# PSUM bank placement and ordering of the final MoE combine: first chunk split over two banks, last chunk's accumulator reusing one of them

A Trainium2 kernel in raw Bass, reviewed for correctness before it was run.

## The reference

~~~python
import numpy as np
import jax
import jax.numpy as jnp
def _softmax(x, axis=-1):
    return jax.nn.softmax(x, axis=axis)
def _gelu(x):
    return jax.nn.gelu(x, approximate=True)
def _silu(x):
    return jax.nn.silu(x)
def _sigmoid(x):
    return jax.nn.sigmoid(x)
def _layernorm(x, axis=-1, eps=1e-05):
    m = jnp.mean(x, axis=axis, keepdims=True)
    v = jnp.var(x, axis=axis, keepdims=True)
    return (x - m) / jnp.sqrt(v + eps)
def _scatter_add(tgt, idx, src, axis=0):
    return tgt.at[idx].add(src)
def _segment_sum(src, seg, n):
    return jax.ops.segment_sum(src, seg, n)
kernel_name = 'mk_seq_postln_d1_jaxref_r8_bd0da1'
def setup_inputs(seed: int=0):
    np.random.seed(seed)
    _w = jnp.asarray
    def _L0_attn_setup():
        import jax, jax.numpy as jnp
        import numpy as np
        B, T, D, H = (4, 256, 128, 16)
        HD = D // H
        EPS = 1e-05
        NEG = 10000000000.0
        key = jax.random.key(seed)
        k1, k2, k3 = jax.random.split(key, 3)
        return {'target': jax.random.normal(k1, (B, T, D), dtype=jnp.float32), 'w_qkv': jax.random.normal(k2, (D, 3 * D), dtype=jnp.float32) * 0.02, 'w_proj': jax.random.normal(k3, (D, D), dtype=jnp.float32) * (0.02 / np.sqrt(24.0)), 'b_proj': jnp.zeros((D,), dtype=jnp.float32), 'ln_gamma': jnp.ones((D,), dtype=jnp.float32), 'ln_beta': jnp.zeros((D,), dtype=jnp.float32)}
    _L0_attn_in = _L0_attn_setup()
    def _L0_ffn_setup():
        import jax, jax.numpy as jnp
        import numpy as np
        B, S, D, E, F = (2, 128, 128, 14, 256)
        key = jax.random.key(seed)
        k0, k1, k2, k3 = jax.random.split(key, 4)
        h = jax.random.normal(k0, (B, S, D), jnp.float32)
        gate_w = jax.random.normal(k1, (E, D), jnp.float32) * 0.02
        w1 = jax.random.normal(k2, (E, D, F), jnp.float32) * (1.0 / np.sqrt(D).astype(np.float32))
        b1 = jnp.zeros((E, F), jnp.float32)
        w2 = jax.random.normal(k3, (E, F, D), jnp.float32) * (1.0 / np.sqrt(F).astype(np.float32))
        b2 = jnp.zeros((E, D), jnp.float32)
        return {'h': h, 'gate_w': gate_w, 'w1': w1, 'b1': b1, 'w2': w2, 'b2': b2}
    _L0_ffn_in = _L0_ffn_setup()
    _d = {'L0_attn_target': _L0_attn_in['target'], 'L0_attn_w_qkv': _L0_attn_in['w_qkv'], 'L0_attn_w_proj': _L0_attn_in['w_proj'], 'L0_attn_b_proj': _L0_attn_in['b_proj'], 'L0_attn_ln_gamma': _L0_attn_in['ln_gamma'], 'L0_attn_ln_beta': _L0_attn_in['ln_beta'], 'L0_ffn_gate_w': _L0_ffn_in['gate_w'], 'L0_ffn_w1': _L0_ffn_in['w1'], 'L0_ffn_b1': _L0_ffn_in['b1'], 'L0_ffn_w2': _L0_ffn_in['w2'], 'L0_ffn_b2': _L0_ffn_in['b2']}
    _x0 = _d['L0_attn_target']
    _d['L0_attn_target'] = jax.random.normal(jax.random.fold_in(jax.random.key(seed), 1), (16, 256, 128), dtype=_x0.dtype)
    del _x0
    return _d
def reference(L0_attn_target, L0_attn_w_qkv, L0_attn_w_proj, L0_attn_b_proj, L0_attn_ln_gamma, L0_attn_ln_beta, L0_ffn_gate_w, L0_ffn_w1, L0_ffn_b1, L0_ffn_w2, L0_ffn_b2):
    def _L0_attn_ref(target, w_qkv, w_proj, b_proj, ln_gamma, ln_beta):
        import jax, jax.numpy as jnp
        import numpy as np
        B, T, D, H = (4, 256, 128, 16)
        HD = D // H
        EPS = 1e-05
        NEG = 10000000000.0
        b, t, d = target.shape
        resid = target
        qkv = target @ w_qkv
        q, k, v = jnp.split(qkv, 3, axis=-1)
        q = q.reshape(b, t, H, HD).transpose(0, 2, 1, 3)
        k = k.reshape(b, t, H, HD).transpose(0, 2, 1, 3)
        v = v.reshape(b, t, H, HD).transpose(0, 2, 1, 3)
        scores = jnp.einsum('bhqd,bhkd->bhqk', q, k) * (1.0 / np.sqrt(HD))
        causal = (jnp.arange(t)[:, None] >= jnp.arange(t)[None, :]).astype(scores.dtype)
        scores = scores * causal - (1.0 - causal) * NEG
        attn = jax.nn.softmax(scores, axis=-1)
        out = jnp.einsum('bhqk,bhkd->bhqd', attn, v)
        out = out.transpose(0, 2, 1, 3).reshape(b, t, d)
        proj = out @ w_proj + b_proj
        x = proj + resid
        mu = jnp.mean(x, axis=-1, keepdims=True)
        var = jnp.var(x, axis=-1, keepdims=True)
        return (x - mu) * jax.lax.rsqrt(var + EPS) * ln_gamma + ln_beta
    def _L0_ffn_ref(h, gate_w, w1, b1, w2, b2):
        import jax, jax.numpy as jnp
        import numpy as np
        B, S, D, E, F = (2, 128, 128, 14, 256)
        Bb, Ss, Dd = h.shape
        x = h.reshape(Bb * Ss, Dd)
        logits = x @ gate_w.T
        probs = jax.nn.softmax(logits, axis=-1)
        top2_p, top2_i = jax.lax.top_k(probs, 2)
        w = top2_p / jnp.maximum(top2_p.sum(-1, keepdims=True), 1e-10)
        hh = jnp.einsum('nd,edf->nef', x, w1) + b1
        hh = jax.nn.gelu(hh, approximate=False)
        all_out = jnp.einsum('nef,efd->ned', hh, w2) + b2
        n = jnp.arange(x.shape[0])
        out0 = all_out[n, top2_i[:, 0]]
        out1 = all_out[n, top2_i[:, 1]]
        moe_out = w[:, 0:1] * out0 + w[:, 1:2] * out1
        result = jnp.clip(x + moe_out, -100.0, 100.0).reshape(Bb, Ss, Dd)
        return result
    x = L0_attn_target
    x = _layernorm(x + _L0_attn_ref(x, L0_attn_w_qkv, L0_attn_w_proj, L0_attn_b_proj, L0_attn_ln_gamma, L0_attn_ln_beta), axis=-1)
    x = _layernorm(x + _L0_ffn_ref(x, L0_ffn_gate_w, L0_ffn_w1, L0_ffn_b1, L0_ffn_w2, L0_ffn_b2), axis=-1)
    return x
_drawn_inputs = setup_inputs
def setup_inputs(seed=0):
    import zlib
    import numpy as np
    out = dict(_drawn_inputs(seed))
    spreads = {'L0_attn_b_proj': (0.0, 0.1),
     'L0_attn_ln_gamma': (1.0, 0.2),
     'L0_attn_ln_beta': (0.0, 0.1),
     'L0_ffn_b1': (0.0, 0.349),
     'L0_ffn_b2': (0.0, 0.1)}
    factors = {'L0_attn_w_qkv': 8.0, 'L0_attn_w_proj': 8.0}
    for name, (base, spread) in spreads.items():
        noise = np.random.default_rng([zlib.crc32(name.encode()), seed]).standard_normal(out[name].shape)
        drawn = base * np.exp(spread * noise) if base else spread * noise
        out[name] = jnp.asarray(drawn.astype(out[name].dtype))
    for name, factor in factors.items():
        out[name] = (out[name] * factor).astype(out[name].dtype)
    return out
~~~

## The kernel before

This version failed with a data race:

~~~text
PsumBankConflict: PSUM bank conflict (core 0): DVE READ(G) and the earlier PE WRITE(G) both use PSUM bank 7, partitions 0-31, and nothing orders them: the earlier instruction is PE instruction #3019 and engine DVE is only synchronized with PE instructions through #3015. Two engines may not access one 2048-byte PSUM bank within the same 32-partition quadrant at the same time, reads included and whether or not their bytes overlap (here partitions 0-127 on PE and 0-127 on DVE): the bank is one single-ported RAM per partition and the hardware does not arbitrate. On trn2 the NEFF runs to completion and NRT reports TRAINIUM_NC_ERROR_TYPE_PSUM_COLLISION (NRT_EXEC_COMPLETED_WITH_ERR, code 1004), a colliding read can return corrupted data and a colliding Activation or DVE write is mostly dropped; measured for every pairing of a PE write, an Activation read or write and a DVE read or write in one block, clean across quadrants and across banks. Order the two with a semaphore wait, or put them on different banks. (neuron-cc's scheduler fences such pairs, in a pass concourse does not run; Tile serializes the accesses to each PSUM bank.)
Prior Instruction I-11930 :  PE Matmult out=[dt.float32@G_set+384:[[512, 128], [1, 128]]] in=[dt.float32@k_stack_set+384:[[4096, 128], [1, 128]], dt.float32@diag_set+896:[[8192, 128], [1, 128]]] start_tensor_calc=False stop_tensor_calc=True tile_size=(128, 128) tile_position=(0, 0)  update:S[acc_done]++1
[cut]
~~~

Parts that the change does not touch are left out, as marked.

~~~python
from contextlib import ExitStack
import concourse.bass as bass
from concourse import mybir
F32 = mybir.dt.float32
BF16 = mybir.dt.bfloat16
U32 = mybir.dt.uint32
I32 = mybir.dt.int32
ALU = mybir.AluOpType
ACT = mybir.ActivationFunctionType
X = mybir.AxisListType.X
P = 128
H = 16
EPS = 1e-5
NEG = -1e30
def after(eng, sem, count):
    if not isinstance(count, int) or count > 0:
        eng.wait_ge(sem, count)
def transformer_layer(nc, x, w_qkv, w_proj, b_proj, ln_gamma, ln_beta, gate_w, w1, b1, w2, b2, out):
    B, T, D = x.shape
    E, _, F = w1.shape
    HD = D // H
    SCALE = float(HD) ** -0.5
    TT = T // P
    NT = B * TT
    FC = F // P
    NP = H // 2
    TILE = P // 2
    SHIFT = 6
    R = 4
    assert D == P and T == 2 * P and H * HD == P
    N = B * T
    REGION = N + P
    ROW = D + 1
    XR = 6
    TILES = -(-(2 * N // P + E - 1) // XR) * XR
    PIECES = 8
    PIECE = P // PIECES
    assert E * PIECES <= P
    HR = 3
    YR = 10
    EXPERT_BITS = 4
    BLOCK_BITS = 10
# ... lines 43 to 51 left out
    sorted_rows = nc.dram_tensor("sorted_rows", (E * REGION + P, ROW), F32, kind="Internal").ap()
    results = nc.dram_tensor("results", (2 * N, D), F32, kind="Internal").ap()
    x_tiles = x.rearrange("b (i p) d -> b p i d", p=P)
    out_chunks = out.rearrange("(c b) (i p) d -> c p (b i) d", b=2, p=P)
    with ExitStack() as ctx:
        def sb(name, shape, dt=F32):
            return ctx.enter_context(nc.sbuf_tensor(name, shape, dt))
        def ps(name, shape, dt=F32):
            return ctx.enter_context(nc.psum_tensor(name, shape, dt))
        def sem(name):
            return ctx.enter_context(nc.semaphore(name))
# ... lines 63 to 79 left out
        beta_all = sb("beta_all", [P, D])
        AT_B1, AT_B2, AT_W2, SIZE = F, F + FC, F + FC + D, F + FC + D + F
        experts = sb("experts", [P, E * SIZE])
        earlier = sb("earlier", [P, P], BF16)
# ... lines 84 to 95 left out
        xres = sb("xres", [P, R, TT, D])
        diag = sb("diag", [P, 2 * NT, P])
        flat = diag[:, :, :].rearrange("p n q -> p (n q)")
        v_aug = flat[:, 0:R * TT * H * 32].rearrange("p (r i h c) -> p r i h c", r=R, i=TT, h=H)
        xT = flat[:, R * TT * H * 32:R * TT * H * 32 + R * T].rearrange("p (r q) -> p r q", r=R)
# ... lines 101 to 132 left out
        x2 = sb("x2", [P, R, 2, TT, ROW])
        x2_all = sb("x2_all", [P, B, TT * D])
        x2T = sb("x2T", [P, R, T])
        top_i = sb("top_i", [P, TT, 8], U32)
# ... lines 137 to 147 left out
        tiles_end = sb("tiles_end", [P, E])
        ended = sb("ended", [P, E])
        skip = sb("skip", [P, E])
        skipped = sb("skipped", [P, E])
        n_ended = sb("n_ended", [P, 1])
        n_skipped = sb("n_skipped", [P, 1])
        tile_f = sb("tile_f", [P, 2])
        expert_part = sb("expert_part", [1, TILES])
        block_part = sb("block_part", [1, TILES])
        expert_sum = sb("expert_sum", [1, TILES // XR])
        block_sum = sb("block_sum", [1, TILES // 2])
        expert_word = sb("expert_word", [1, TILES // XR], I32)
        block_word = sb("block_word", [1, TILES // 2], I32)
        CH = 2 * TT
        NCH = NT // CH
        diff = sb("diff", [P, NT])
        exp2 = sb("exp2", [P, NT])
        esum = sb("esum", [P, NT])
        wgt = sb("wgt", [P, NT, 2])
        assert PIECE <= XR + YR
        tile_rows = sb("tile_rows", [P, XR + YR, ROW])
        rows = tile_rows[:, 0:XR]
        y_rows = tile_rows[:, XR:XR + YR]
        pad = tile_rows[:, 0:PIECE]
        rows_t = sb("rows_t", [P, HR, P])
        expert_now = probs[:, :, :].rearrange("p n q -> p (n q)")[:, 0:XR * SIZE].rearrange("p (s n) -> p s n", s=XR)
        hT = sb("hT", [P, HR, FC, P])
        got = [stack[:, :, :, :].rearrange("p r h q -> p (r h q)").bitcast(F32)[:, 0:NT * D].rearrange(
            "p (i d) -> p i d", d=D) for stack in (q_stack, k_stack)]
        late = probs[:, :, :].rearrange("p n q -> p (n q)")
        OUT = 4
        clipped = late[:, 0:2 * CH * D].rearrange("p (c i d) -> p c i d", c=2, d=D)
        fin = late[:, 2 * CH * D:(2 + OUT) * CH * D].rearrange("p (c i d) -> p c i d", c=OUT, d=D)
        minus_mean = sb("minus_mean", [P, 2, CH])
        stats3 = sb("stats3", [P, CH, 6])
        moments3 = sb("moments3", [P, CH, 2])
        var_eps3 = sb("var_eps3", [P, 2, CH])
        neg_mean3 = sb("neg_mean3", [P, 2, CH])
        rstd3 = sb("rstd3", [P, 2, CH])
        S = [ps(f"S{i}", [P, 1024]) for i in range(2)]
        M_both = ps("M", [P, 1024])
        M = [M_both[:, 512 * i:512 * i + 512] for i in range(2)]
        O = ps("O", [P, 512])
        G = ps("G", [P, 512])
        M1_bf = M[1][:, :].bitcast(BF16)
        acc = [G, O, *(S[i // 2][:, (i % 2) * 512:(i % 2) * 512 + CH * D] for i in range(4)), *M]
        hidden = [S[i // FC][:, (i % FC) * 512:(i % FC) * 512 + P] for i in range(2 * FC)]
        wqk_in = sem("wqk_in")
        weights_in = sem("weights_in")
        experts_in = sem("experts_in")
        consts = sem("consts")
        masks = sem("masks")
        folded = sem("folded")
        consts_v = sem("consts_v")
        warmed = sem("warmed")
        consts_p = sem("consts_p")
        shift_consts = sem("shift_consts")
        keys_zeroed = [sem(f"keys_zeroed{i}") for i in range(R)]
        queries_zeroed = [sem(f"queries_zeroed{i}") for i in range(R)]
        gate_turned = sem("gate_turned")
        x_in = [sem(f"x_in{i}") for i in range(R)]
        xres_in = [sem(f"xres_in{i}") for i in range(R)]
        stacked = [sem(f"stacked{i}") for i in range(R)]
        shifted = sem("shifted")
        xT_ready = sem("xT_ready")
        xT_copied = sem("xT_copied")
        qk_ready = sem("qk_ready")
        h_split = sem("h_split")
        rest_left = sem("rest_left")
        m_split = sem("m_split")
        l_split = sem("l_split")
        v_ready = sem("v_ready")
        v_copied = sem("v_copied")
        m_ready = sem("m_ready")
        m_reduced = sem("m_reduced")
        shift_hi = sem("shift_hi")
        shift_made = sem("shift_made")
        shift_turned = sem("shift_turned")
        shift_copied = sem("shift_copied")
        s_ready = sem("s_ready")
        exp_done = sem("exp_done")
        masked = sem("masked")
        pv_done = sem("pv_done")
        o_copied = sem("o_copied")
        o_turned = sem("o_turned")
        inverted = sem("inverted")
        o_normed = sem("o_normed")
        on_turned = sem("on_turned")
        on_copied = sem("on_copied")
        proj_ready = sem("proj_ready")
        residuals = sem("residuals")
# ... lines 239 to 280 left out
        rows_turned = sem("rows_turned")
        rows_copied = sem("rows_copied")
        expert_ready = sem("expert_ready")
        got_in = [sem(f"got_in{i}") for i in range(NCH)]
        minus_mean_done = sem("minus_mean_done")
        acc_done = sem("acc_done")
        diag_done = sem("diag_done")
        clipped_done = sem("clipped_done")
        x3_done = sem("x3_done")
        x3_last = sem("x3_last")
# ... lines 291 to 296 left out
        h_ready = sem("h_ready")
        gelu_done = sem("gelu_done")
        y_biased = sem("y_biased")
        layer2_done = sem("layer2_done")
        moe_aggr = sem("moe_aggr")
# ... lines 302 to 304 left out
        out_sent = [sem(f"out_sent{i}") for i in range(OUT)]
        first_in = sem("first_in")
        def run(eng, body):
            for t in range(B + 6):
                body(t, t % R, t // R)
        def run_tiles(eng, body):
            for s in range(TILES + 5):
                body(s, s % XR, s // XR)
        def x3(c, i):
            return x2_all[:, 2 * c + i // TT, (i % TT) * D:(i % TT) * D + D]
        def run_chunks(eng, *stages):
            def body(c, half):
# ... lines 317 to 321 left out
        M_UNITS = [(1, 0, 2), (1, 2, 2), (0, 0, 4), (1, 4, 2), (1, 6, 2), (0, 4, 4)]
        NM = len(M_UNITS)
        assert NP == 8
        SELECTED = (3, 4, 5, 6)
# ... lines 326 to 349 left out
        def _(sp):
# ... lines 351 to 356 left out
            for to, row in ((bproj_all, b_proj), (gamma_all, ln_gamma), (beta_all, ln_beta)):
                sp.dma_start(to[:, :], row.rearrange("(o d) -> o d", o=1).broadcast_to([P, D])).then_inc(weights_in, 16)
            def load_experts(t):
                by_expert = experts[:, :].rearrange("p (e n) -> p e n", e=E)
# ... lines 361 to 365 left out
                with nc.allow_non_contiguous_dma(reason="small"):
                    for to, part in {4: [w1_part], 5: w2_parts, 6: [b2_part, *b1_parts]}[t]:
                        sp.dma_start(to, part).then_inc(experts_in, 16)
            def body(t, r, lap):
                if t + 1 >= R and on(t + 1):
# ... lines 371 to 409 left out
                if t == B + 4:
                    sp.wait_ge(iotas, 6)
                    sp.dma_start(sorted_rows[bass.ds(E * REGION, P)], pad[:, 0]).then_inc(padded, 16)
            run(sp, body)
            sp.wait_ge(words_done, 2)
            blocks = [0]
            def load_rows(s, q, turn):
                if is_tile(s):
# ... lines 418 to 427 left out
                    wait_apart(sp, rows_turned, s - XR + 1, ids_copied)
                    sp.dma_start(rows[:, q], sorted_rows[bass.ds(n * P, P)]).then_inc(rows_in[q], 16)
            run_tiles(sp, load_rows)
            for q in range(YR):
                sp.wait_ge(sent[q], 16 * len(range(q, TILES, YR)))
            by_chunk = results.rearrange("(k p c i) d -> c k p i d", k=2, p=P, i=CH)
            for c in range(NCH):
                if c >= 2:
                    sp.wait_ge(got_in[c - 2], 32)
                if c == 0:
                    for k in range(2):
                        sp.dma_start(got[k][:, 0:TT], by_chunk[c, k, :, 0:TT]).then_inc(first_in, 16)
                    for k in range(2):
                        sp.dma_start(got[k][:, TT:CH], by_chunk[c, k, :, TT:CH]).then_inc(got_in[c], 16)
                else:
                    for k in range(2):
                        sp.dma_start(got[k][:, bass.ts(c, CH)], by_chunk[c, k]).then_inc(got_in[c], 16)
            def store(c, half):
                wait_apart(sp, fin_done, c + 1 if c < NCH - 1 else NCH + 1)
                sp.dma_start(out_chunks[c], fin[:, c % OUT]).then_inc(out_sent[c % OUT], 16)
            run_chunks(sp, (4, store))
            for i in range(OUT):
                sp.wait_ge(out_sent[i], 16 * len(range(i, NCH, OUT)))
        @block.gpsimd
        def _(pool):
            pool.memset(ident[:, :], 0.0).then_inc(consts, 1)
            pool.memset(minus_half[:, :], -0.5).then_inc(consts, 1)
            pool.wait_ge(consts, 2)
            pool.affine_select(out=ident[:, :], in_=ident[:, :], compare_op=ALU.not_equal, fill=1.0, base=0,
                               pattern=[[-1, P]], channel_multiplier=1).then_inc(consts, 1)
            pool.wait_ge(consts, 3)
            pool.tensor_copy(ident_bf[:, :], ident[:, :]).then_inc(consts, 1)
            pool.memset(zeroed(k_stack[:, 0]), 0).then_inc(keys_zeroed[0], 1)
            pool.memset(shift_ones[:, :], 1.0).then_inc(shift_consts, 1)
# ... lines 462 to 551 left out
            def send(s, q, turn):
                if is_tile(s - 5):
                    slot = (s - 5) % YR
                    pool.wait_ge(y_biased, s - 4)
                    pool.indirect_dma_start(results, bass.IndirectOffsetOnAxis(ap=y_rows[:, slot, D:ROW].bitcast(U32), axis=0),
                                            y_rows[:, slot, 0:D], None, bounds_check=2 * N - 1, oob_is_err=False).then_inc(sent[slot], 16)
            run_tiles(pool, send)
            def add_up(c, half):
                residual = x2_all[:, bass.ts(c, 2), :].rearrange("p b (i d) -> p (b i) d", d=D)
                first = 0
                if c == 0:
                    pool.wait_ge(clipped_done, 1)
                    pool.tensor_tensor(residual[:, 0:TT], clipped[:, half, 0:TT], residual[:, 0:TT], ALU.add)
                    first = TT
                end = CH - 1 if c < NCH - 1 else TT
                pool.wait_ge(clipped_done, c + 2)
                pool.tensor_tensor(residual[:, first:end], clipped[:, half, first:end], residual[:, first:end], ALU.add).then_inc(x3_done, 1)
            def invert(c, half):
                after(pool, fin_done, c - 1)
# ... lines 571 to 577 left out
        def _(act):
            act.wait_ge(consts, 4)
            act.activation(warm[:, :], minus_half[:, 0:1], ACT.Exp).then_inc(warmed, 1)
            def body(t, r, lap):
                for u in range(NP):
# ... lines 583 to 641 left out
                    if u == 7 and on(t - 5):
                        act.wait_ge(x2_done, t - 4)
                        act.copy(x2[:, (r - 5) % R, 1, :, 0:D], x2[:, (r - 5) % R, 0, :, 0:D]).then_inc(x2_twice, 1)
                        act.copy(x2_all[:, t - 5].rearrange("p (i d) -> p i d", i=TT), x2[:, (r - 5) % R, 0, :, 0:D]).then_inc(x2_kept, 1)
                    if u == 7 and on(t - 3):
                        act.wait_ge(pv_done, 4 * (t - 3) + 2)
# ... lines 648 to 652 left out
            def layers(s, q, turn):
                if is_tile(s):
                    act.wait_ge(rows_turned, s + 1)
                    after(act, h_ready, FC * (s - HR + 1))
                    act.copy(rows_t[:, s % HR], (G, O)[s % 2][:, 0:P]).then_inc(rows_copied, 1)
                if is_tile(s - 2):
                    after(act, layer2_done, s - 2 - HR + 1)
                    for f in range(FC):
                        act.wait_ge(h_ready, FC * (s - 2) + f + 1)
                        act.activation(hT[:, (s - 2) % HR, f], hidden[s % 2 * FC + f], ACT.Gelu,
                                       bias=expert_now[:, (s - 2) % XR, AT_B1 + f:AT_B1 + f + 1]).then_inc(gelu_done, 1)
                n = s - XR
                if n == 0:
# ... lines 666 to 670 left out
                if 0 <= n < 2 * NT:
                    act.activation(diag[:, n], ident[:, :], ACT.Copy, scale=wgt[:, n // 2, n % 2:n % 2 + 1]).then_inc(diag_done, 1)
            run_tiles(act, layers)
            def finish(c, half):
# ... lines 675 to 686 left out
        def _(dve):
# ... lines 688 to 740 left out
            def body(t, r, lap):
# ... lines 742 to 752 left out
                def reduce(i):
# ... lines 754 to 759 left out
                    dve.tensor_reduce(row_max[:, (r - 2) % R, :, g0:g0 + ng, half],
                                      M_both[:, :].rearrange("p (a h k) -> p a h k", a=2, h=ng), X, ALU.max).then_inc(m_reduced, 1)
                def turned_heads(i):
                    return G[:, :].rearrange("p (h c) -> p h c", h=H)
# ... lines 764 to 855 left out
                if on(t - 5):
                    dve.wait_ge(gate_ready, t - 4)
                    logits = M[0][:, T:T + TT * E].rearrange("p (i e) -> p i e", i=TT)
                    for i in range(TT):
                        dve.max(top_v_all[:, t - 5, i], logits[:, i]).then_inc(top_done, 1)
                    wait_apart(dve, top_done, TT * (t - 4))
                    for i in range(TT):
# ... lines 863 to 891 left out
            dve.tensor_reduce(n_skipped[:, :], skipped[:, :], X, ALU.add).then_inc(table, 1)
            dve.tensor_scalar(tile_f[:, 0:1], n_ended[:, :], float(E - 1), None, ALU.min).then_inc(tile_f_done, 1)
            dve.wait_ge(table, 9)
            dve.tensor_tensor(tile_f[:, 1:2], tile_no[:, :], n_skipped[:, :], ALU.add).then_inc(tile_f_done, 1)
            dve.wait_ge(tile_turned, 1)
            dve.tensor_tensor(expert_part[:, :].rearrange("p (i q) -> p i q", q=XR),
                              G[0:1, 0:TILES].rearrange("p (i q) -> p i q", q=XR),
                              expert_unit[:, None, :].broadcast_to([1, TILES // XR, XR]), ALU.mult).then_inc(tile_parts, 1)
            dve.scalar_tensor_tensor(out=block_part[:, :].rearrange("p (i q) -> p i q", q=2),
                                     in0=G[0:1, P:P + TILES].rearrange("p (i q) -> p i q", q=2), scalar=float(E * (REGION // P)),
                                     in1=block_unit[:, None, :].broadcast_to([1, TILES // 2, 2]),
                                     op0=ALU.min, op1=ALU.mult).then_inc(tile_parts, 1)
            dve.wait_ge(tile_parts, 2)
            dve.tensor_reduce(expert_sum[:, :], expert_part[:, :].rearrange("p (i q) -> p i q", q=XR), X, ALU.add).then_inc(tile_sums, 1)
            dve.tensor_reduce(block_sum[:, :], block_part[:, :].rearrange("p (i q) -> p i q", q=2), X, ALU.add).then_inc(tile_sums, 1)
            dve.wait_ge(tile_sums, 2)
            dve.tensor_copy(expert_word[:, :], expert_sum[:, :]).then_inc(words_done, 1)
            dve.tensor_copy(block_word[:, :], block_sum[:, :]).then_inc(words_done, 1)
            dve.wait_ge(exp2_done, 1)
            dve.tensor_scalar(esum[:, :], exp2[:, :], 1.0, None, ALU.add).then_inc(wt, 1)
            dve.wait_ge(wt, 1)
            dve.reciprocal(wgt[:, :, 0], esum[:, :]).then_inc(wt, 1)
            dve.wait_ge(wt, 2)
            dve.tensor_tensor(wgt[:, :, 1], wgt[:, :, 0], exp2[:, :], ALU.mult).then_inc(wt, 1)
            dve.wait_ge(words_done, 2)
            dve.wait_ge(experts_in, 96)
            dve.wait_ge(pv_done, 4 * B)
            word = [0]
            def layers(s, q, turn):
                if is_tile(s):
                    if q == 0:
                        word[0] = experts_of(dve, turn)
                    e = expert(word[0], q)
                    after(dve, y_biased, s - XR + 1)
                    dve.tensor_copy(expert_now[:, q], experts[:, bass.ds(e * SIZE, SIZE)]).then_inc(expert_ready, 1)
                if is_tile(s - 1):
                    after(dve, sent[(s - 1) % YR], 16 * ((s - 1) // YR))
                    dve.wait_ge(rows_turned, s)
                    dve.tensor_copy(y_rows[:, (s - 1) % YR, D:ROW].bitcast(U32),
                                    rows[:, (s - 1) % XR, D:ROW].bitcast(U32)).then_inc(ids_copied, 1)
                if is_tile(s - 5):
                    dve.wait_ge(layer2_done, s - 4)
                    dve.tensor_tensor(y_rows[:, (s - 5) % YR, 0:D], M[(s - 5) % 2][:, 0:D], expert_now[:, (s - 5) % XR, AT_B2:AT_W2],
                                      ALU.add).then_inc(y_biased, 1)
            run_tiles(dve, layers)
            def clip(c, half):
                after(dve, x3_done, c - 1)
                in_rows = acc[c][:, :].rearrange("p (i d) -> p i d", d=D)
                first = 0
                if c == 0:
                    dve.wait_ge(acc_done, 1)
                    dve.tensor_scalar(clipped[:, half, 0:TT], in_rows[:, 0:TT], 100.0, -100.0, ALU.min, ALU.max).then_inc(clipped_done, 1)
                    first = TT
                dve.wait_ge(acc_done, c + 2)
                dve.tensor_scalar(clipped[:, half, first:CH], in_rows[:, first:CH], 100.0, -100.0,
                                  ALU.min, ALU.max).then_inc(clipped_done, 1)
                wait_apart(dve, clipped_done, c + 2)
                for i in range(CH - 1 if c < NCH - 1 else TT, CH):
                    last = dve.tensor_tensor(x3(c, i), clipped[:, half, i], x3(c, i), ALU.add)
                last.then_inc(x3_last, 1)
            def measure(c, half):
                wait_apart(dve, x3_last, c + 1)
                for i in reversed(range(CH)):
                    if i == (CH - 2 if c < NCH - 1 else TT - 1):
                        dve.wait_ge(x3_done, c + 1)
                    last = dve.bn_stats(stats3[:, i], x3(c, i))
                last.then_inc(stats3_done, 1)
                wait_apart(dve, stats3_done, c + 1)
                after(dve, negated, c)
                for i in range(CH):
                    last = dve.bn_aggr(moments3[:, i], stats3[:, i])
                last.then_inc(moe_aggr, 1)
                dve.wait_ge(moe_aggr, c + 1)
                after(dve, minus_mean_done, c - 1)
                dve.tensor_scalar(var_eps3[:, half], moments3[:, :, 1], EPS, None, ALU.add).then_inc(moe_var, 1)
                if c == NCH - 1:
                    dve.wait_ge(moe_rstd, c + 1)
                    dve.wait_ge(out_sent[c % OUT], 16 * (c // OUT))
                    for i in range(TT, CH):
                        last = dve.tensor_scalar(fin[:, c % OUT, i], x3(c, i), moments3[:, i, 0:1], rstd3[:, half, i:i + 1],
                                                 ALU.subtract, ALU.mult)
                    last.then_inc(fin_done, 1)
            run_chunks(dve, (1, clip), (2, measure))
        @block.tensor
        def _(pe):
            pe.wait_ge(consts, 4)
            def scores(t, r, s, n):
                after(pe, exp_done, NP * s + n - 1)
                if n == 0:
                    pe.wait_ge(shifted, 32 * (s + 1))
                    if t == 3:
                        pe.wait_ge(numbered, 2 + E + 2 + XR + 2)
                b = s % R
                for half, at, nq in ((0, 0, T), (1, T, P)):
                    for a in range(2):
                        rows = slice(TILE * a, TILE * a + TILE)
                        last = pe.matmul(S[n % 2][:, 512 * a + at:512 * a + at + nq], k_stack[rows, b, n, half * P:half * P + P],
                                         q_stack[rows, b, n, T - nq:T], start=(half == 0), stop=True, skip_group_check=True)
                if n not in SELECTED:
                    for c in range(2):
                        for a in range(2):
                            rows = slice(TILE * a, TILE * a + TILE)
                            diag = S[n % 2][:, 512 * a:512 * a + 2 * T].rearrange("p (k q) -> p k q", k=2)[:, :, TILE * c:TILE * c + TILE]
                            last = pe.matmul(diag, mask_s[rows, c], ident_fold[rows, None, :].broadcast_to([TILE, 2, TILE]), start=False,
                                             stop=True, skip_group_check=True)
                last.then_inc(s_ready, 1)
            def maxima(t, r, i):
# ... lines 999 to 1011 left out
                for j in range(ng):
                    for a in range(2):
                        rows = slice(TILE * a, TILE * a + TILE)
                        pe.matmul(M[a][:, j * keys:j * keys + keys], q_stack[rows, b, g0 + j, half * P:half * P + P],
                                  k_stack[rows, b, g0 + j, 0:keys], start=(j == 0), stop=False, skip_group_check=True)
                for c in range(2):
                    for a in range(2):
                        rows = slice(TILE * a, TILE * a + TILE)
                        diag = M[a][:, :].rearrange("p (h k) -> p h k", h=ng)[:, :, keys - P + TILE * c:keys - P + TILE * c + TILE]
                        last = pe.matmul(diag, mask_m[rows, c], ident_fold[rows, None, :].broadcast_to([TILE, ng, TILE]), start=False,
                                         stop=(c == 1), skip_group_check=True)
                last.then_inc(m_ready, 1)
            def values(t, r, s, k):
# ... lines 1025 to 1034 left out
                for half, of, nq in ((0, 0, T), (1, T, P)):
                    for j in range(4):
                        h = 4 * k + j
                        last = pe.matmul(O[32 * j:32 * j + 32, at + T - nq:at + T], v_aug[:, b, half, h],
                                         probs[:, h // 2, (h % 2) * (T + P) + of:(h % 2) * (T + P) + of + nq],
                                         start=(half == 0), stop=(half == 1), skip_group_check=True)
                last.then_inc(pv_done, 1)
            def turn_heads(t, i):
                for k in range(4):
                    last = pe.transpose(G[:, k * P:k * P + P], heads_t[:, k, i * P:i * P + P], ident[:, :])
                last.then_inc(o_turned, 1)
            def turn_x(t, r, lap):
# ... lines 1047 to 1051 left out
                for i in range(TT):
                    last = pe.transpose(G[:, i * P:i * P + P], xin[:, r, i], ident[:, :])
                last.then_inc(xT_ready, 1)
            def project(t, r):
# ... lines 1056 to 1058 left out
                for w in range(2):
                    last = pe.matmul(G[:, w * T:w * T + T], wqk[:, w], xT[:, r], start=True, stop=True)
                last.then_inc(qk_ready, 1)
            def body(t, r, lap):
                for u in range(NP):
# ... lines 1064 to 1070 left out
                    if u == 7 and on(t - 5):
                        pe.wait_ge(x2T_copied, t - 4)
                        for i in range(TT):
                            last = pe.matmul(M[0][:, T + i * E:T + i * E + E], x2T[:, (r - 5) % R, i * P:i * P + P], gate_t[:, :],
                                             start=True, stop=True)
                        last.then_inc(gate_ready, 1)
                    if u == 0 and on(t) and early(t):
                        turn_x(t, r, lap)
                        project(t, r)
                        if t == 0:
                            pe.wait_ge(weights_in, 80)
                            pe.transpose(M[0][:, 0:E], gate_raw[:, :], ident[0:E, 0:E]).then_inc(gate_turned, 1)
                    if u == 2 and on(t) and not early(t):
                        project(t, r)
                    if u == 1 and on(t - 6):
# ... lines 1086 to 1091 left out
                        for i, part in enumerate((region_bf, seen[q])):
                            pe.matmul(rank, ones_bf[:, :], part[:, None, :].broadcast_to([P, TT, E]), start=(i == 0), stop=False,
                                      skip_group_check=True)
                        for i in range(TT - 1):
                            pe.matmul(rank[:, i + 1:TT], ones_bf[:, :], both[:, q, i, None, :].broadcast_to([P, TT - 1 - i, E]),
                                      start=False, stop=False, skip_group_check=True)
                        pe.matmul(rank, earlier[:, :], both[:, q, 0:TT], start=False, stop=True,
                                  skip_group_check=True).then_inc(rank_ready, 1)
                    if u == 1 and on(t) and not early(t):
                        turn_x(t, r, lap)
# ... lines 1102 to 1110 left out
                    if u == 4 and on(t):
# ... lines 1112 to 1116 left out
                        for i in range(TT):
                            last = pe.matmul(O[:, i * P:i * P + P], xT[:, r, i * P:i * P + P], wqk_raw[:, 2 * D:3 * D],
                                             start=True, stop=True)
                        last.then_inc(v_ready, 1)
                    if u == 5 and on(t - 4):
                        pe.wait_ge(o_normed, 2 * (t - 4) + 1)
                        turn_heads(t, 1)
                    if u == 7 and on(t - 4):
                        pe.wait_ge(on_copied, t - 3)
                        for i in range(TT):
                            last = pe.matmul(G[:, i * P:i * P + P], heads_n_t[:, i * P:i * P + P], wproj[:, :],
                                             start=True, stop=True)
                        last.then_inc(proj_ready, 1)
                    if pv_quad(t, u) and on(pv_quad(t, u)[0]):
# ... lines 1131 to 1135 left out
                    if u == 6 and on(t - 5):
# ... lines 1137 to 1140 left out
                        for i in range(TT):
                            last = pe.transpose(M[0][:, i * P:i * P + P], x2[:, (r - 5) % R, 0, i, 0:D], ident[:, :])
                        last.then_inc(x2T_ready, 1)
                    if u == 6 and on(t - 4):
                        pe.wait_ge(o_normed, 2 * (t - 3))
                        for i in range(TT):
                            last = pe.transpose(G[:, i * P:i * P + P], heads[:, i], ident[:, :])
                        last.then_inc(on_turned, 1)
            run(pe, body)
            pe.wait_ge(seen_done, B + 1)
            pe.wait_ge(y_ready, B)
            pe.wait_ge(seen_widened, 1)
            pe.matmul(G[:, 0:E], ones_bf[:, :], seen[B % 2], start=True, stop=True)
            pe.matmul(G[0:E * PIECES, E:E + 1], seen_wide[:, :, :].rearrange("p e j -> p (e j)"), ones_bf[:, 0:1], start=True, stop=True).then_inc(counts_ready, 1)
            pe.wait_ge(tile_f_done, 2)
            for w in range(2):
                last = pe.transpose(G[0:1, w * P:w * P + P], tile_f[:, w:w + 1], ident[:, :])
            last.then_inc(tile_turned, 1)
            pe.wait_ge(words_done, 2)
            pe.wait_ge(experts_in, 96)
            pe.wait_ge(o_copied, 2 * B)
            pe.wait_ge(exp_done, NP * B)
            pe.wait_ge(m_reduced, NM * B)
            def layers(s, q, turn):
                if is_tile(s):
                    pe.wait_ge(rows_in[q], 16 * (turn + 1))
                    after(pe, rows_copied, s - 1)
                    pe.transpose((G, O)[s % 2][:, 0:P], rows[:, q, 0:D], ident[:, :]).then_inc(rows_turned, 1)
                if is_tile(s - 2):
                    pe.wait_ge(rows_copied, s - 1)
                    pe.wait_ge(expert_ready, s - 1)
                    after(pe, gelu_done, FC * (s - 3))
                    for f in range(FC):
                        pe.matmul(hidden[s % 2 * FC + f], expert_now[:, (s - 2) % XR, f * P:f * P + P], rows_t[:, (s - 2) % HR],
                                  start=True, stop=True).then_inc(h_ready, 1)
                if is_tile(s - 4):
                    pe.wait_ge(gelu_done, FC * (s - 3))
                    after(pe, y_biased, s - 5)
                    for f in range(FC):
                        last = pe.matmul(M[s % 2][:, 0:D], hT[:, (s - 4) % HR, f],
                                         expert_now[:, (s - 4) % XR, AT_W2 + f * D:AT_W2 + f * D + D],
                                         start=(f == 0), stop=(f == FC - 1))
                    last.then_inc(layer2_done, 1)
            run_tiles(pe, layers)
            pe.wait_ge(x2_kept, B)
            for c in range(NCH):
                if c == 0:
                    pe.wait_ge(rows_copied, TILES)
                if c == 2:
                    pe.wait_ge(gelu_done, FC * TILES)
                if c == 6:
                    pe.wait_ge(y_biased, TILES)
                pe.matmul(acc[c][:, :], ident[:, :], x2_all[:, bass.ts(c, 2), :].rearrange("p b n -> p (b n)"), start=True, stop=False,
                          skip_group_check=True)
            pe.wait_ge(diag_done, 2 * NT)
            for c in range(NCH):
                pe.wait_ge(got_in[c] if c else first_in, 32)
                for i in range(CH):
                    n = CH * c + i
                    if n == TT:
                        last.then_inc(acc_done, 1)
                        pe.wait_ge(got_in[c], 32)
                    for k in range(2):
                        last = pe.matmul(acc[c][:, i * D:i * D + D], diag[:, 2 * n + k], got[k][:, n], start=False, stop=(k == 1),
                                         skip_group_check=True)
                last.then_inc(acc_done, 1)
_INS = ['L0_attn_target', 'L0_attn_w_qkv', 'L0_attn_w_proj', 'L0_attn_b_proj', 'L0_attn_ln_gamma', 'L0_attn_ln_beta',
        'L0_ffn_gate_w', 'L0_ffn_w1', 'L0_ffn_b1', 'L0_ffn_w2', 'L0_ffn_b2']
_OUTS = [((16, 256, 128), 'float32')]
def kernel(**inputs):
    import numpy as _np
    import concourse.bacc as _bacc
    from concourse import mybir as _mybir
    from concourse.bass_utils import run_bass_kernel_spmd as _run
    nc = _bacc.Bacc("TRN2", target_bir_lowering=False, num_devices=1)
    arrays, args = {}, []
    for name in _INS:
        a = _np.ascontiguousarray(inputs[name])
        arrays[f"in_{name}_dram"] = a
        args.append(nc.dram_tensor(f"in_{name}_dram", a.shape, _mybir.dt.from_np(a.dtype), kind="ExternalInput").ap())
    for i, (shape, dtype) in enumerate(_OUTS):
        dt = _mybir.dt.from_np(_np.dtype(dtype))
        args.append(nc.dram_tensor(f"out_{i}_dram", shape, dt, kind="ExternalOutput").ap())
    transformer_layer(nc, *args)
    r = _run(nc, [arrays], core_ids=[0])
    got = tuple(r.results[0][f"out_{i}_dram"] for i in range(len(_OUTS)))
    return got[0]
~~~

## The change

The combine sums, per chunk of four row tiles, the residual and the two weighted expert results in PSUM, and the Vector engine clips the sum. To let clipping start as soon as the first two row tiles have arrived, chunk 0 is split into two half accumulators in separate banks, G and M[1]. All eight banks are then taken, so chunk 7 goes into G, and its residual matmul is issued only after the first half of chunk 0 has been clipped. The other chunks keep one bank each, and the waits for earlier users of the banks move in front of all residual matmuls.

~~~diff
--- before.py
+++ after.py
@@ -189,9 +189,10 @@
         M = [M_both[:, 512 * i:512 * i + 512] for i in range(2)]
         O = ps("O", [P, 512])
         G = ps("G", [P, 512])
         M1_bf = M[1][:, :].bitcast(BF16)
-        acc = [G, O, *(S[i // 2][:, (i % 2) * 512:(i % 2) * 512 + CH * D] for i in range(4)), *M]
+        acc = [None, O, *(S[i // 2][:, (i % 2) * 512:(i % 2) * 512 + CH * D] for i in range(4)), M[0], G]
+        first_acc = (G[:, 0:TT * D], M[1][:, 0:TT * D])
         hidden = [S[i // FC][:, (i % FC) * 512:(i % FC) * 512 + P] for i in range(2 * FC)]
         wqk_in = sem("wqk_in")
         weights_in = sem("weights_in")
         experts_in = sem("experts_in")
@@ -935,17 +936,17 @@
                                       ALU.add).then_inc(y_biased, 1)
             run_tiles(dve, layers)
             def clip(c, half):
                 after(dve, x3_done, c - 1)
-                in_rows = acc[c][:, :].rearrange("p (i d) -> p i d", d=D)
-                first = 0
                 if c == 0:
-                    dve.wait_ge(acc_done, 1)
-                    dve.tensor_scalar(clipped[:, half, 0:TT], in_rows[:, 0:TT], 100.0, -100.0, ALU.min, ALU.max).then_inc(clipped_done, 1)
-                    first = TT
-                dve.wait_ge(acc_done, c + 2)
-                dve.tensor_scalar(clipped[:, half, first:CH], in_rows[:, first:CH], 100.0, -100.0,
-                                  ALU.min, ALU.max).then_inc(clipped_done, 1)
+                    for i in range(2):
+                        dve.wait_ge(acc_done, i + 1)
+                        dve.tensor_scalar(clipped[:, half, TT * i:TT * i + TT], first_acc[i].rearrange("p (i d) -> p i d", d=D), 100.0, -100.0,
+                                          ALU.min, ALU.max).then_inc(clipped_done, 1)
+                else:
+                    dve.wait_ge(acc_done, c + 2)
+                    dve.tensor_scalar(clipped[:, half], acc[c][:, :].rearrange("p (i d) -> p i d", d=D), 100.0, -100.0,
+                                      ALU.min, ALU.max).then_inc(clipped_done, 1)
                 wait_apart(dve, clipped_done, c + 2)
                 for i in range(CH - 1 if c < NCH - 1 else TT, CH):
                     last = dve.tensor_tensor(x3(c, i), clipped[:, half, i], x3(c, i), ALU.add)
                 last.then_inc(x3_last, 1)
@@ -1182,29 +1183,32 @@
                                          start=(f == 0), stop=(f == FC - 1))
                     last.then_inc(layer2_done, 1)
             run_tiles(pe, layers)
             pe.wait_ge(x2_kept, B)
-            for c in range(NCH):
-                if c == 0:
-                    pe.wait_ge(rows_copied, TILES)
-                if c == 2:
-                    pe.wait_ge(gelu_done, FC * TILES)
-                if c == 6:
-                    pe.wait_ge(y_biased, TILES)
-                pe.matmul(acc[c][:, :], ident[:, :], x2_all[:, bass.ts(c, 2), :].rearrange("p b n -> p (b n)"), start=True, stop=False,
+            pe.wait_ge(rows_copied, TILES)
+            pe.wait_ge(gelu_done, FC * TILES)
+            pe.wait_ge(y_biased, TILES)
+            def residual(to, b, nb):
+                pe.matmul(to, ident[:, :], x2_all[:, b:b + nb, :].rearrange("p b n -> p (b n)"), start=True, stop=False,
                           skip_group_check=True)
+            for i in range(2):
+                residual(first_acc[i], i, 1)
+            for c in range(1, NCH - 1):
+                residual(acc[c][:, :], 2 * c, 2)
             pe.wait_ge(diag_done, 2 * NT)
             for c in range(NCH):
-                pe.wait_ge(got_in[c] if c else first_in, 32)
+                if c == 2:
+                    pe.wait_ge(clipped_done, 1)
+                    residual(acc[NCH - 1][:, :], 2 * (NCH - 1), 2)
                 for i in range(CH):
+                    if i == 0 or (c == 0 and i == TT):
+                        pe.wait_ge(first_in if c == 0 and i == 0 else got_in[c], 32)
                     n = CH * c + i
-                    if n == TT:
+                    to = acc[c][:, i * D:i * D + D] if c else first_acc[i // TT][:, i % TT * D:i % TT * D + D]
+                    for k in range(2):
+                        last = pe.matmul(to, diag[:, 2 * n + k], got[k][:, n], start=False, stop=(k == 1), skip_group_check=True)
+                    if i == CH - 1 or (c == 0 and i == TT - 1):
                         last.then_inc(acc_done, 1)
-                        pe.wait_ge(got_in[c], 32)
-                    for k in range(2):
-                        last = pe.matmul(acc[c][:, i * D:i * D + D], diag[:, 2 * n + k], got[k][:, n], start=False, stop=(k == 1),
-                                         skip_group_check=True)
-                last.then_inc(acc_done, 1)
 _INS = ['L0_attn_target', 'L0_attn_w_qkv', 'L0_attn_w_proj', 'L0_attn_b_proj', 'L0_attn_ln_gamma', 'L0_attn_ln_beta',
         'L0_ffn_gate_w', 'L0_ffn_w1', 'L0_ffn_b1', 'L0_ffn_w2', 'L0_ffn_b2']
 _OUTS = [((16, 256, 128), 'float32')]
 def kernel(**inputs):
~~~

## The check

The check is the build for the chip, then a run in the instruction-level simulator with its race detector on. The run must end, and the outputs must be finite and agree with the reference within bounds. The ways it can end:

A. it passes
B. a data race: two accesses to the same memory (SBUF, PSUM or DRAM) that nothing orders, a PSUM bank conflict among them
C. a semaphore race: a wait that different increments can meet, or an increment or clear that is not ordered with a wait and can change what the wait sees
D. deadlock or hang: instructions wait on each other for ever, whether the build finds the cycle, the simulator stops, or the run times out
E. NaN or inf turns up in an output or on the way
F. wrong values: finite, but they differ from the reference by more than the check allows
G. a read of memory that was never written or still holds another tile's data, or an access out of bounds
H. the build refuses the kernel: no space, an operand or instruction that the hardware rules do not allow, or a check of the builder such as low-precision accumulation
I. the chip stops the program with an error

## The review, before the run

**PSUM banks.** S takes banks 0–3, M takes 4–5, O takes 6 and G takes 7. After the change chunk 0 uses G and M[1], chunk 1 uses O, chunks 2–5 use the four S halves, chunk 6 uses M[0] and chunk 7 uses G. `acc` has eight entries. The `None` at index 0 is never indexed: the Vector engine takes the `c == 0` branch, PE uses `if c else first_acc...`, and the residual loop runs over 1..6.

**The old conflict.** DVE reads G after `acc_done` reaches 1, which the last matmul of i=1 raises. PE's next matmuls (i=2,3) now go to M[1], then chunk 1 goes to O. These are different banks, so the reported pair is gone.

**Reuse of G.** This place deserves the least trust. PE next writes G in `residual(acc[NCH - 1][:, :], 2 * (NCH - 1), 2)`, behind `pe.wait_ge(clipped_done, 1)`. The first increment of `clipped_done` is on the tensor_scalar that reads `first_acc[0]`, so the read is complete. DVE does not touch G again until clip(7), which waits for `acc_done` 9. M[1] is read by the second clip and PE does not write it again.

**Earlier users.** PE waits for `rows_copied` at TILES (ACT reads of G and O), `gelu_done` at FC*TILES (ACT reads of S) and `y_biased` at TILES (DVE reads of M) before any residual matmul. With TILES = 78 each semaphore reaches its count without further PE work, so moving the waits forward closes no cycle.

**Counts.** `acc_done` rises at i=1 and i=3 of chunk 0 and once per later chunk: 2 + 7 = 9. The waits are 1, 2, then c+2 up to 9. `clipped_done` gets two increments in chunk 0 and one per later chunk, so the waits at c+2 in `clip` and `add_up` still match. `first_in` and each `got_in[c]` receive two DMA completions of 16 and are waited at 32.

**Deadlock.** At c=2 PE needs clip(0)'s first half. That needs `acc_done` 1, raised in chunk 0 after `first_in`. In clip(0), `after(dve, x3_done, c - 1)` asks for -1 and emits no wait. The SP loads depend on no clip. There is no cycle.

**x2_all.** The late residual reads batches 14 and 15 while DVE and Pool write early chunks in place; the bytes are disjoint. Chunk 7 is overwritten only after `acc_done` 9, after its residual. In chunk 0, Pool's first add writes batch 0 after `clipped_done` 1, which follows the batch 0 residual matmul. ACT's original writes are covered by `x2_kept`.

**Pool's split add.** Only the second add of chunk 0 increments `x3_done`. Both run on one in-order engine, and each core finishes its share of the first before the second. The second's completion therefore covers the first for DVE's `wait_ge(x3_done, c + 1)`.

**Shared SBUF.** `clipped` lies over `expert_now`. The first clip follows PE's last layer matmul, and also `gelu_done`, through `acc_done`. Reuse of a `clipped` half is still guarded by `x3_done`.

**Accumulate bits.** The Trainium skill page on PSUM says a start matmul clears the bits of the whole bank. Each bank gets exactly one start per accumulation: G[:, 0:256], M[1][:, 0:256], then G[:, 0:512] after its first use ended. The half residuals set bits on exactly the 256 columns that the diag matmuls add to. Columns 256–511 are not read in that phase.

**Shapes and indices.** A half residual moves `x2_all[:, b:b+1, :]` as 256 columns, a full one 512. `i % TT * D` gives 0 and 128. Chunk 0's n runs 0..3 over both halves in the right order. The tensor_scalar operands are [128, 2, 128] or [128, 4, 128] on both sides.

**Numerics.** The operands and the order of sums per element are unchanged.

What remains is code that earlier runs may not have reached, mainly the first-chunk split on SP and Pool and the lines not shown.

A 0.90, B 0.04, C 0.01, D 0.01, E 0.005, F 0.015, G 0.01, H 0.005, I 0.005

Forecast: A

## The result

The version failed with a semaphore race.

~~~text
SemaphoreRace: SP (I-1853) waits for semaphore $248 fin_done >= 7, which can be met by Activation (I-4656) (incremented it to 7) and also by Activation (I-4656) (incremented it to 7), Activation (I-4660) (incremented it to 9): on hardware the wait may pass after either.
~~~

## The repair

A later version passed the same check. Against the failing version:

~~~diff
--- before.py
+++ after.py
@@ -299,18 +299,19 @@
         gelu_done = sem("gelu_done")
         y_biased = sem("y_biased")
         layer2_done = sem("layer2_done")
         moe_aggr = sem("moe_aggr")
         moe_var = sem("moe_var")
         moe_rstd = sem("moe_rstd")
         fin_done = sem("fin_done")
         out_sent = [sem(f"out_sent{i}") for i in range(OUT)]
         first_in = sem("first_in")
+        fin_last = sem("fin_last")
         def run(eng, body):
             for t in range(B + 6):
                 body(t, t % R, t // R)
         def run_tiles(eng, body):
             for s in range(TILES + 5):
                 body(s, s % XR, s // XR)
         def x3(c, i):
             return x2_all[:, 2 * c + i // TT, (i % TT) * D:(i % TT) * D + D]
         def run_chunks(eng, *stages):
@@ -438,19 +439,21 @@
                 if c == 0:
                     for k in range(2):
                         sp.dma_start(got[k][:, 0:TT], by_chunk[c, k, :, 0:TT]).then_inc(first_in, 16)
                     for k in range(2):
                         sp.dma_start(got[k][:, TT:CH], by_chunk[c, k, :, TT:CH]).then_inc(got_in[c], 16)
                 else:
                     for k in range(2):
                         sp.dma_start(got[k][:, bass.ts(c, CH)], by_chunk[c, k]).then_inc(got_in[c], 16)
             def store(c, half):
-                wait_apart(sp, fin_done, c + 1 if c < NCH - 1 else NCH + 1)
+                wait_apart(sp, fin_done, c + 1)
+                if c == NCH - 1:
+                    sp.wait_ge(fin_last, 1)
                 sp.dma_start(out_chunks[c], fin[:, c % OUT]).then_inc(out_sent[c % OUT], 16)
             run_chunks(sp, (4, store))
             for i in range(OUT):
                 sp.wait_ge(out_sent[i], 16 * len(range(i, NCH, OUT)))
         @block.gpsimd
         def _(pool):
             pool.memset(ident[:, :], 0.0).then_inc(consts, 1)
             pool.memset(minus_half[:, :], -0.5).then_inc(consts, 1)
             pool.wait_ge(consts, 2)
@@ -965,19 +968,19 @@
                 dve.wait_ge(moe_aggr, c + 1)
                 after(dve, minus_mean_done, c - 1)
                 dve.tensor_scalar(var_eps3[:, half], moments3[:, :, 1], EPS, None, ALU.add).then_inc(moe_var, 1)
                 if c == NCH - 1:
                     dve.wait_ge(moe_rstd, c + 1)
                     dve.wait_ge(out_sent[c % OUT], 16 * (c // OUT))
                     for i in range(TT, CH):
                         last = dve.tensor_scalar(fin[:, c % OUT, i], x3(c, i), moments3[:, i, 0:1], rstd3[:, half, i:i + 1],
                                                  ALU.subtract, ALU.mult)
-                    last.then_inc(fin_done, 1)
+                    last.then_inc(fin_last, 1)
             run_chunks(dve, (1, clip), (2, measure))
         @block.tensor
         def _(pe):
             pe.wait_ge(consts, 4)
             def scores(t, r, s, n):
                 after(pe, exp_done, NP * s + n - 1)
                 if n == 0:
                     pe.wait_ge(shifted, 32 * (s + 1))
                     if t == 3:
@@ -1178,28 +1181,30 @@
                     pe.wait_ge(gelu_done, FC * (s - 3))
                     after(pe, y_biased, s - 5)
                     for f in range(FC):
                         last = pe.matmul(M[s % 2][:, 0:D], hT[:, (s - 4) % HR, f],
                                          expert_now[:, (s - 4) % XR, AT_W2 + f * D:AT_W2 + f * D + D],
                                          start=(f == 0), stop=(f == FC - 1))
                     last.then_inc(layer2_done, 1)
             run_tiles(pe, layers)
             pe.wait_ge(x2_kept, B)
-            pe.wait_ge(rows_copied, TILES)
-            pe.wait_ge(gelu_done, FC * TILES)
-            pe.wait_ge(y_biased, TILES)
             def residual(to, b, nb):
                 pe.matmul(to, ident[:, :], x2_all[:, b:b + nb, :].rearrange("p b n -> p (b n)"), start=True, stop=False,
                           skip_group_check=True)
-            for i in range(2):
-                residual(first_acc[i], i, 1)
-            for c in range(1, NCH - 1):
+            pe.wait_ge(rows_copied, TILES)
+            residual(first_acc[0], 0, 1)
+            residual(acc[1][:, :], 2, 2)
+            pe.wait_ge(gelu_done, FC * TILES)
+            for c in range(2, NCH - 2):
                 residual(acc[c][:, :], 2 * c, 2)
+            pe.wait_ge(y_biased, TILES)
+            residual(first_acc[1], 1, 1)
+            residual(acc[NCH - 2][:, :], 2 * (NCH - 2), 2)
             pe.wait_ge(diag_done, 2 * NT)
             for c in range(NCH):
                 if c == 2:
                     pe.wait_ge(clipped_done, 1)
                     residual(acc[NCH - 1][:, :], 2 * (NCH - 1), 2)
                 for i in range(CH):
                     if i == 0 or (c == 0 and i == TT):
                         pe.wait_ge(first_in if c == 0 and i == 0 else got_in[c], 32)
                     n = CH * c + i
~~~

## Which parts matter

Each of these was run through the same check:

- the repair without its part at lines 1187 to 1189 (from `pe.wait_ge(rows_copied, TILES)`) of the failing version: passed the check
- only the part of the repair at lines 1187 to 1189 (from `pe.wait_ge(rows_copied, TILES)`) of the failing version: failed with a data race ("PsumBankConflict: PSUM bank conflict (core 0): PE WRITE(M) and the earlier DVE READ(M) both use PSUM bank 4, partitions 0-31, and nothing orders them: the earlier instruction is DVE instruction #880 and engine PE is only synchronized with DVE instructions through #879. Two engines may not access one 2048-byte PSUM bank within the same 32-partition quadrant at the same time, reads included and whether or not their bytes overlap (here partitions 0-127 on DVE and 0-127 on PE): the bank is one single-ported RAM per partition and the hardware does not arbitra")
- the repair without its part at lines 447 to 447 (from `wait_apart(sp, fin_done, c + 1 if c < NCH - 1 else NCH + 1)`) of the failing version: deadlocked ("DeadlockException: Deadlock detected! / simulate(): machine quiescent with 5 timeline(s) still parked — deadlock: /   core 0 I-12002: parked on SemWait { wait: SyncWait { sync_type: semaphore, id: 97, ant_name: Some("barrier_Pool_Activation_PE_DVE_SP_release"), wait_mode: sem_ge_imm, wait_value: Some(1), wait_reg: None }, receive_overhead_ns: 4 }")
- the repair without its part at lines 1193 to 1197 (from `for i in range(2):`) of the failing version: failed with a data race ("PsumBankConflict: PSUM bank conflict (core 0): PE WRITE(M) and the earlier DVE READ(M) both use PSUM bank 4, partitions 0-31, and nothing orders them: the earlier instruction is DVE instruction #880 and engine PE is only synchronized with DVE instructions through #879. Two engines may not access one 2048-byte PSUM bank within the same 32-partition quadrant at the same time, reads included and whether or not their bytes overlap (here partitions 0-127 on DVE and 0-127 on PE): the bank is one single-ported RAM per partition and the hardware does not arbitra")
- only the part of the repair at lines 308 to 308 (from `def run(eng, body):`) of the failing version: failed with a semaphore race, as before
- only the part of the repair at lines 1193 to 1197 (from `for i in range(2):`) of the failing version: failed with a semaphore race, as before

## Why

**The fault.** One semaphore, `fin_done`, is raised by two engines, and SP waits on values in the middle of its count. NT = 16 * 2 = 32 and CH = 4, so NCH = 8. SP's line is `wait_apart(sp, fin_done, c + 1 if c < NCH - 1 else NCH + 1)`: the waits are 1 to 7 for chunks 0 to 6, and 9 for chunk 7. Nine increments for eight chunks are one per chunk from Activation's `finish` (its body is left out, but the message names Activation) and one more from DVE. The DVE one is the last line of `measure`, under `if c == NCH - 1:`:

`last.then_inc(fin_done, 1)`

Among these waits, the count 7 belongs only to c = 6. It is meant to say that Activation has finished chunk 6. It is sound only if DVE's increment cannot be among the first seven.

**What orders DVE's increment.** Before it, DVE waits for `moe_rstd` at 8 and for `out_sent[c % OUT]` at 16 * (7 // 4) = 16, which is chunk 3's store. Earlier in `measure` it also waits for `negated` at 7 and `minus_mean_done` at 6, both raised in lines left out. Pool's `invert` begins with `after(pool, fin_done, c - 1)`, which is 6 for chunk 7. If `moe_rstd` is raised there, in lines left out, DVE's increment follows six of Activation's. No printed line makes it follow the seventh. So 7 can mean seven chunks from Activation, or six plus DVE's half of chunk 7.

**The message.** Activation raised `fin_done` to 7 (I-4656) and to 9 (I-4660). The 8 between them is DVE's if Activation raises once per chunk. The simulated order was then the harmless one, and the checker objects to the order not being enforced. Why it lists "I-4656, I-4660" as the second way to meet the wait is not explained by anything shown.

**Where it came from.** Both lines are in the version before the change and the diff does not touch them. That version stopped at the PSUM conflict. The change removed that stop, and the next report is this older fault.

**The repair.** A new semaphore `fin_last` takes DVE's increment. As far as the printed code and the messages show, `fin_done` then has a single incrementing engine, and SP waits for `c + 1` in every chunk, plus `fin_last` at 1 for chunk 7. This is a cure: each value of `fin_done` again names one event.

The declaration alone, at line 308, changes nothing: it failed as before. Moving DVE's increment without changing SP's wait (the repair without line 447) deadlocks. SP's `store` for c = 7, the last store, waits for 9, and with DVE's increment moved to `fin_last` only Activation's eight are left. No later line supplies the ninth. The printed part of that message shows only a barrier wait, so this reading comes from the code. Changing the DVE line alone was not run, nor was line 447 alone.

**Unrelated lines.** The reshuffle of PE's bank waits has nothing to do with the fault. With the old waits at 1187 to 1189 kept in front, the repair still passes. The new residual block at 1193 to 1197 alone fails as before. The two parts belong together: removing the waits without adding the new block leaves PE's residual write into M[0], bank 4, unordered after a DVE read, and both such runs report that conflict. The semaphore parts without either PE part were not run; the evidence suggests they are enough.

## On a chip

Yes, it could: if DVE's half of chunk 7 finishes before Activation's chunk 6, SP's wait at 7 passes early and the store of `fin[:, 2]` can send chunk 2's old rows in place of chunk 6's, silently. This rests on the code and on the Trainium skill's architecture overview, by which engines run in parallel and are ordered only through semaphores; no chip run is shown, and how often the order would turn is unknown.

## The review in hindsight

The PSUM analysis held: the reported conflict was gone, and the wait before G is reused was traced correctly. The miss is in the step headed "Counts". It adds up `acc_done`, `clipped_done`, `first_in` and `got_in`, the semaphores near the diff, and never `fin_done`, which the same chunk pipeline also uses.

The last sentence says "What remains is code that earlier runs may not have reached". That was the right worry, but C still got 0.01 and the code was not counted. The earlier version had stopped at a PSUM conflict in this phase, so that run had not vetted the waits behind it.

The printed lines were enough to raise the suspicion. SP's `NCH + 1` asks for nine increments over eight chunks, and DVE's `last.then_inc(fin_done, 1)` is conditional on the last chunk, so another engine must supply the other eight. Asking what keeps DVE's increment after the seventh of those finds, in the printed lines, `moe_rstd`, `out_sent` of chunk 3, `negated` at 7, `minus_mean_done` at 6 and, if `moe_rstd` comes from Pool's `invert`, `fin_done` at 6; none of these visibly follows Activation's seventh increment. Activation's body and most of `invert` are left out, and they show what raises `moe_rstd`, `negated` and `minus_mean_done`, so the printed lines support a suspicion and not a proof.

## What to carry to other kernels

When two engines increment one semaphore, list every wait on a value below the total and show which increments can make it up. If a late increment from one engine can stand in for an earlier one from the other, give it its own semaphore, and in the same edit lower the waiter's old count and make the waiter wait on the new semaphore too; moving the increment without changing the wait deadlocked here. After repairing a fault that stopped a run, count the unchanged code behind it too: the stopped run did not check it.
